# A change to a kernel

A Trainium2 kernel in raw Bass. Each change is traced through the code before it is run; then its result is given, and at the end why.

## The inputs

The reference program's inputs, by name, type and shape:

~~~text
x: float32 [256, 512]
src: int32 [4096]
dst: int32 [4096]
edge_weight: float32 [4096]
L0_gnn_weight: float32 [512, 512]
L0_gnn_bias: float32 [512]
L0_mix_Wq: float32 [512, 512]
L0_mix_bq: float32 [512]
L0_mix_Wk: float32 [512, 512]
L0_mix_bk: float32 [512]
L0_mix_Wv: float32 [512, 512]
L0_mix_bv: float32 [512]
L0_mix_Wp: float32 [512, 512]
L0_mix_bp: float32 [512]
L0_ffn_r_w1: float32 [512, 128]
L0_ffn_r_b1: float32 [128]
L0_ffn_r_w2: float32 [128, 3]
L0_ffn_r_b2: float32 [3]
L0_ffn_wq0: float32 [512, 512]
L0_ffn_wk0: float32 [512, 512]
L0_ffn_wv0: float32 [512, 512]
L0_ffn_wo0: float32 [512, 512]
L0_ffn_wq1: float32 [512, 512]
L0_ffn_wk1: float32 [512, 256]
L0_ffn_wv1: float32 [512, 256]
L0_ffn_wo1: float32 [512, 512]
L0_ffn_wq2: float32 [512, 512]
L0_ffn_wk2: float32 [512, 64]
L0_ffn_wv2: float32 [512, 64]
L0_ffn_wo2: float32 [512, 512]
L1_gnn_Wm: float32 [512, 256]
L1_gnn_bm: float32 [256]
L1_gnn_W1: float32 [512, 128]
L1_gnn_b1: float32 [128]
L1_gnn_gamma: float32 [128]
L1_gnn_beta: float32 [128]
L1_gnn_W2: float32 [128, 512]
L1_gnn_b2: float32 [512]
L1_mix_Wq: float32 [512, 512]
L1_mix_Wk: float32 [512, 512]
L1_mix_Wv: float32 [512, 512]
L1_mix_Wo: float32 [512, 512]
L1_mix_omega_q: float32 [64, 64]
L1_mix_omega_k: float32 [64, 64]
L1_ffn_router_w1: float32 [128, 512]
L1_ffn_router_b1: float32 [128]
L1_ffn_router_w2: float32 [8, 128]
L1_ffn_router_b2: float32 [8]
L1_ffn_norm_s_w: float32 [512]
L1_ffn_norm_s_b: float32 [512]
L1_ffn_norm_t_w: float32 [512]
L1_ffn_norm_t_b: float32 [512]
L1_ffn_sp_in_w: float32 [4, 1536, 512]
L1_ffn_sp_in_b: float32 [4, 1536]
L1_ffn_sp_out_w: float32 [4, 512, 512]
L1_ffn_sp_out_b: float32 [4, 512]
L1_ffn_tq_w: float32 [4, 512, 512]
L1_ffn_tq_b: float32 [4, 512]
L1_ffn_tk_w: float32 [4, 512, 512]
L1_ffn_tk_b: float32 [4, 512]
L1_ffn_tv_w: float32 [4, 512, 512]
L1_ffn_tv_b: float32 [4, 512]
L1_ffn_tp_w: float32 [4, 512, 512]
L1_ffn_tp_b: float32 [4, 512]
L1_ffn_cross_in_w: float32 [1536, 512]
L1_ffn_cross_in_b: float32 [1536]
L1_ffn_cross_out_w: float32 [512, 512]
L1_ffn_cross_out_b: float32 [512]
L1_ffn_norm_mlp_w: float32 [512]
L1_ffn_norm_mlp_b: float32 [512]
L1_ffn_mlp_w1: float32 [2048, 512]
L1_ffn_mlp_b1: float32 [2048]
L1_ffn_mlp_w2: float32 [512, 2048]
L1_ffn_mlp_b2: float32 [512]
~~~

## The kernel

This version passes the check below. Parts that the changes do not touch are left out, as marked.

~~~python
from contextlib import ExitStack
import numpy as np
import concourse.bass as bass
from concourse import mybir
ALU = mybir.AluOpType
ACT = mybir.ActivationFunctionType
AX = mybir.AxisListType
F32 = mybir.dt.float32
BF16 = mybir.dt.bfloat16
I32 = mybir.dt.int32
F32R = mybir.dt.float32r
P = 128
N = 256
D = 512
H = 8
NT = N // P
DC = D // P
HP = H // 2
# ... lines 19 to 28 left out
K0, K1 = 3, 4
SMALLEST = 2.0 ** -120
EPS = 1e-5
SCALE = 0.125
MASKED = -1e30
# ... lines 34 to 41 stand in the diff
PART = {"q": 0, "k": 1, "v": 2, "o": 3}
BIAS_ROWS = ["mix_v", "mix_k", "gnn", "mix_p", "graph_in", "graph_out", "sp_v", "tm_v", "cr_v", "cr_o", "down"]
ROW_BEFORE = {"mix_k": ["mix_v", "mix_k"], "mix_q": ["gnn", "mix_p"], "graph": ["graph_in", "graph_out"],
              "tm_v": ["tm_v"], "cr_v": ["cr_v"], "cr_o": ["cr_o"], "down_0": ["down"]}
STATIC_ROWS = [r for r in BIAS_ROWS if r not in ("sp_v", "tm_v")]
# ... lines 47 to 59 left out
def both(*names):
    return [f"{n}.{t}" for n in names for t in range(2)]
def by_half(name):
    return [f"{name}.{n}" for n in range(2 * NT)]
def attention_jobs(a):
    out = []
    for p in range(HP + 2):
        out += [f"{a}.s{h}" for h in pair_of(p)] + [f"{a}_v.1"][0:p == 1] + meanwhile(a, p) + [f"{a}.r0"][0:p == HP]
        out += [f"{a}.t{h}" for h in pair_of(p - 1)] + [f"{a}.r1"][0:p == HP]
    return out
JOBS = (["gateT"] + both("xT0", "mix_v", "mix_k", "mix_q", "gnn") + both("mix.kv")
        + by_half("mix.num") + ["cnt.late"] + both("mix.oT") + ["mix_p.0", "cntT", "mix_p.1"] + both("adj")
        + both("xT1") + ["r0.hid", "r0.out"] + both("ffn_q", "ffn_k") + ["ffn_v.0"]
# ... lines 73 to 80 stand in the diff
ROTATING = 6
IOTA_BANK, FIRST_ON_ALL = ROTATING - 1, JOBS.index("mix.kv.0")
def turns():
    first = FIRST_ON_ALL % (ROTATING - 1)
    order = [i % (ROTATING - 1) for i in range(FIRST_ON_ALL)]
# ... lines 86 to 114 left out
RING_AT, RING_WIDTH, RING_HOLDS = ring()
def loads_until(n):
    return sum(RING_HOLDS[m] is not None for m in range(n % RAW, n + 1, RAW))
# ... lines 118 to 123 left out
LN_IN0, LN_FFN, LN_IN1, LN_GRAPH, LN_X3, LN_Z, LN_MLP = range(7)
def build(nc, x, edges, gate, cols, rows, router_rows, routers, omegas, weights, ffn_w, sp_w, tm_w,
          sp_cols, tm_cols, sp_row, tm_row, out):
    with ExitStack() as ctx:
        def sb(name, shape, dt=F32):
            return ctx.enter_context(nc.sbuf_tensor(name, shape, dt))
        def sem(name):
            return ctx.enter_context(nc.semaphore(name))
# ... lines 132 to 135 left out
        X = sb("X", [P, NT, D])
        XN = sb("XN", [P, NT, D])
        ZN = sb("ZN", [P, NT, D])
# ... lines 139 to 144 left out
        OT = [sb(f"OT{i}", [P, DC, N], F32R) for i in range(2)]
        zT = [sb(f"zT{i}", [P, N], F32R) for i in range(2)]
        Q = sb("Q", [P, DC, N])
        K = sb("K", [P, DC, N])
        V = sb("V", [P, NT, HP, P + 1])
        O = sb("O", [P, NT, D])
# ... lines 151 to 164 left out
        ident = sb("ident", [P, P])
# ... lines 166 to 184 left out
        mv = sb("mv", [P, NT, 2])
        ve = sb("ve", [P, NT])
        rstd = sb("rstd", [P, NT])
# ... lines 188 to 198 left out
        pool_c = sb("pool_c", [P, DC])
        hid_c = sb("hid_c", [P, 1])
        r = sb("r", [1, 64])
        ridx = sb("ridx", [1, 4], I32)
# ... lines 203 to 209 left out
        graph_out = K[:, :, :].rearrange("p (t a) n -> p t (a n)", t=NT)
# ... lines 211 to 222 left out
        xsf = K
# ... lines 224 to 228 left out
        raw_loaded = [sem(f"raw_loaded{i}") for i in range(RAW)]
        high_done = sem("high_done")
        low_done = [sem("low_by_pool"), sem("low_by_vector")]
        high_taken = sem("high_taken")
        full_form = sem("full_form")
        split_high = sem("split_high")
        split_low = sem("split_low")
        q_high, q_low, k_high = sem("q_high"), sem("q_low"), sem("k_high")
        row_loaded = [sem(f"row_loaded{i}") for i in range(ROWS)]
        full = [sem(f"bank_full{i}") for i in range(ROTATING)]
        read = [sem(f"bank_read{i}") for i in range(ROTATING)]
        acc_full, acc_read = sem("acc_full"), sem("acc_read")
        x_loaded = [sem(f"x_loaded{t}") for t in range(NT)]
        edges_loaded, params_loaded = sem("edges_loaded"), sem("params_loaded")
        scol_loaded, tcol_loaded = sem("scol_loaded"), sem("tcol_loaded")
        consts = sem("consts")
        gate_max, gate_neg, gate_exp = sem("gate_max"), sem("gate_neg"), sem("gate_exp")
        hots_src, hots_src_by_vector = sem("hots_src"), sem("hots_src_by_vector")
        hots_dst, hots_weighted = sem("hots_dst"), sem("hots_weighted")
        weight_parts = sem("weight_parts")
        hots_plain, hots_scaled = sem("hots_plain"), sem("hots_scaled")
# ... lines 250 to 255 stand in the diff
        phi_in, phi_exp, phi_ready = sem("phi_in"), sem("phi_exp"), sem("phi_ready")
        score_max, sums_inverted = sem("score_max"), sem("sums_inverted")
        heads_high = sem("heads_high")
        heads_low = [sem("heads_low_by_vector"), sem("heads_low_by_pool")]
        logit_max, logit_exp, route_ready = sem("logit_max"), sem("logit_exp"), sem("route_ready")
        out_ready, out_stored = sem("out_ready"), sem("out_stored")
        dve_step = sem("dve_step")
        def bank(job):
            return banks[TURN[job][1]]
        def filled(eng, job):
            eng.wait_ge(full[TURN[job][1]], TURN[job][0] + 1)
        def stored(eng, job):
            eng.wait_ge(read[TURN[job][1]], TURN[job][0] + 1)
        def full_of(job):
            return full[TURN[job][1]]
        def read_of(job):
            return read[TURN[job][1]]
# ... lines 273 to 279 left out
        def raw(k, choice=None):
            at = RING_AT[k] % RAW
# ... lines 282 to 287 left out
        def high_out(eng, job):
            eng.wait_ge(high_taken, HIGH.index(job) + 1)
# ... lines 290 to 295 left out
        def hots_free(eng, g):
            if g >= 6:
                eng.wait_ge(phi_ready, 4)
# ... lines 299 to 306 left out
        def token(t):
            return slice(t * P, (t + 1) * P)
# ... lines 309 to 319 left out
        def _(sp):
# ... lines 321 to 335 left out
            def load_quarter(w, c, choice=0):
                family, part = (w.split("_") + [""])[:2]
# ... lines 338 to 357 left out
            for w in WEIGHTS:
                if w in CANDIDATES:
                    load_candidates(w)
                if w == "ffn_q":
                    sp.wait_ge(route_ready, 1)
                    index["ffn"] = nc.sync.value_load(ridx[0:1, 0:1], min_val=0, max_val=K0 - 1)
                if w == "sp_q":
                    sp.wait_ge(route_ready, 2)
# ... lines 366 to 388 left out
            for t in range(NT):
                sp.wait_ge(out_ready, t + 1)
                sp.dma_start(out[t * P:(t + 1) * P, :], ZN[:, t, :]).then_inc(out_stored, 16)
            sp.wait_ge(out_stored, 16 * NT)
        @block.tensor
        def _(pe):
            mm, transpose = nc.tensor.matmul, nc.tensor.transpose
            def take(job):
                turn, b = TURN[job]
                if turn:
                    pe.wait_ge(read[b], turn)
                return banks[b]
            def keep_warm(n, ps=acc[0]):
                for _ in range(n):
                    mm(ps[:, 0:P], ident[:, :], ident[:, :], start=True, stop=True)
            def three(out, lhs, rhs, first, last):
# ... lines 405 to 415 stand in the diff
                last.then_inc(full_of(f"{w}.{t}"), 1)
            def features_with_high(ps, w, src, j, cs, begin):
                for c in cs:
                    low_ready(pe, quarter(w, c))
                    for f in range(2):
                        for part in parts(quarter(w, c)):
                            mm(ps[:, f * N:(f + 1) * N], part[:, token(2 * (j % 2) + f)], src[0][:, c, :],
                               start=begin, stop=False, skip_group_check=True)
                            begin = False
# ... lines 425 to 432 left out
            def turn_tile(prefix, src, n, t):
                pe.wait_ge(ln_out, 2 * n + t + 1)
                ps = take(f"{prefix}.{t}")
                for c in range(DC):
                    last = transpose(ps[:, token(c)], src[:, t, token(c)], ident[:, :])
                last.then_inc(full_of(f"{prefix}.{t}"), 1)
# ... lines 439 to 441 left out
            def per_token(w, src, t, turned=None):
                if turned:
                    high_out(pe, f"{turned}.{t}")
                ps = take(f"{w}.{t}")
                with_high(ps, w, src, t)
                if turned:
                    stored(pe, f"{turned}.{t}")
                with_low(ps, w, src, t)
            LAG = 2
            def both_tiles(w, src):
                pss = [take(f"{w}.{t}") for t in range(NT)]
# ... lines 453 to 469 left out
            def routed_halves(w, src, high, low):
                pss = [take(f"{w}.{j}") for j in range(2)]
# ... lines 472 to 492 left out
            def projected(w, name):
                pss = [take(f"{w}.{t}") for t in range(NT)]
# ... lines 495 to 507 left out
            def per_feature(w, src, j, job=None, heads=None):
# ... lines 509 to 514 left out
                features_with_low(ps, w, src, j, range(DC)).then_inc(full_of(job or f"{w}.{j % 2}"), 1)
            def fresh_features(w, jobs, src, high, low):
                pss = [take(job) for job in jobs]
                for i in range(2):
                    high(i)
                    for j in range(2):
                        features_with_high(pss[j], w, src, j, (2 * i, 2 * i + 1), i == 0)
                for i in range(2):
                    low(i)
                    if i == 0:
                        for j in range(2):
# ... lines 526 to 541 stand in the diff
            def edge_group(g):
                if g in SOURCES_BY_VECTOR:
                    pe.wait_ge(hots_src_by_vector, SOURCES_BY_VECTOR.index(g) + 1)
                else:
                    pe.wait_ge(hots_src, EG * (g + 1))
                pe.wait_ge(hots_weighted, g + 1)
                h, _ = hots(g)
                for c in range(EG):
                    for t in range(NT):
                        last = mm(acc[t][:, :], h[:, c, 0, token(t)], h[:, c, 2:4, :], start=g == c == 0, stop=False,
                                  skip_group_check=True)
                last.then_inc(hots_used, 1)
            def late_counts():
# ... lines 555 to 563 left out
                last.then_inc(full_of("cnt.late"), 1)
# ... lines 565 to 574 left out
            def linear_sums(name, kphi, first):
                pe.wait_ge(phi_ready, first + 2)
                for i in range(2):
# ... lines 578 to 582 left out
                    last.then_inc(full_of(f"{name}.kv.{i}"), 1)
            def linear_products(name, qphi, first):
                pe.wait_ge(phi_ready, first + 4)
                for i in range(2):
                    stored(pe, f"{name}.kv.{i}")
                for n in range(2 * NT):
                    t, i = divmod(n, 2)
                    ps = take(f"{name}.num.{n}")
                    for k in range(2):
                        p = 2 * i + k
# ... lines 593 to 609 stand in the diff
                last.then_inc(full_of(f"r{n}.hid"), 1)
            def router_logits(n):
                stored(pe, f"r{n}.hid")
                ps = take(f"r{n}.out")
                a, b = COLS[f"r{n}_w2"]
                mm(ps[0:1, 0:b - a], hid_c[:, :], col[:, a:b], start=True, stop=True)\
                    .then_inc(full_of(f"r{n}.out"), 1)
            def attention(name, behind_scores):
                a, causal = ATTENTIONS.index(name), name == "tm"
                def scores(pair):
# ... lines 620 to 626 left out
                    pss = [take(f"{name}.s{h}") for h in pair]
# ... lines 628 to 630 left out
                    if not causal:
                        for t in range(NT):
                            at, last_tile = slice(t * N, (t + 1) * N), t == NT - 1
                            for q, k in ((0, 0), (0, 1), (1, 0)):
                                for i in range(2):
                                    last = mm(pss[i][:, at], halves_of(QR[q], token(t))[i],
                                              halves_of(KR[k], slice(None))[i], start=t == q == k == 0, stop=q == 1,
                                              skip_group_check=True)
                                    if last_tile and q == 1:
                                        last.then_inc(full_of(f"{name}.s{pair[i]}"), 1)
# ... lines 641 to 645 left out
                    for i in range(2):
# ... lines 647 to 649 left out
                        last.then_inc(full_of(f"{name}.s{pair[i]}"), 1)
# ... lines 651 to 656 left out
                def values(p):
# ... lines 658 to 662 left out
                    at = p % 2 * N
# ... lines 664 to 672 left out
                def spread_sums(j):
                    pe.wait_ge(sums_inverted, 2 * a + j + 1)
                    ps = take(f"{name}.r{j}")
                    for p in (2 * j, 2 * j + 1):
                        for t in range(NT):
                            at = p % 2 * N + t * P
# ... lines 679 to 713 left out
            for _ in both_tiles("mix_v", XT):
# ... lines 715 to 780 left out
            for t in range(NT):
                high_out(pe, f"xT2.{t}")
                for c in range(DC):
                    for i, part in enumerate(graph_w(c * N, N)):
                        mm(ps[:, t * N:(t + 1) * N], XT[0][:, c, token(t)], part, start=t == c == i == 0, stop=False,
                           skip_group_check=True)
# ... lines 787 to 800 left out
            for i, table in enumerate((attT, att)):
# ... lines 802 to 806 left out
                last.then_inc(full_of(f"g.msg.{i}"), 1)
# ... lines 808 to 815 left out
            last.then_inc(full_of("g.hid"), 1)
            for j in range(2):
                per_feature("per_q", XT, j)
            pe.wait_ge(ln_out, 2 * LN_GRAPH + 2)
# ... lines 820 to 822 left out
            last.then_inc(full_of("g.zT"), 1)
            for j in range(2):
                stored(pe, f"per_k.{j}")
            for job, lhs in (("kf", K), ("kn", ksq)):
                for t in range(NT):
# ... lines 828 to 834 left out
                    last.then_inc(full_of(f"per.{job}.{t}"), 1)
            for j in range(2):
                stored(pe, f"per_q.{j}")
            for job, rhs in (("qf", Q), ("qn", qsq)):
                for j in range(2):
# ... lines 840 to 843 left out
                    last.then_inc(full_of(f"per.{job}.{j}"), 1)
# ... lines 845 to 848 left out
            pe.wait_ge(graph_bias, 3)
            for t in range(NT):
                ps = take(f"g.out.{t}")
                three(ps[:, :], of(zT, slice(None), token(t)), graph_w(DC * (N + HID), D), True, False)
# ... lines 853 to 871 stand in the diff
                per_feature("sp_k", XT, j)
            per_token("sp_v", XT, 0)
            attention("sp", lambda: per_token("sp_v", XT, 1))
            per_feature("tm_k", XT2, 1)
            per_token("tm_v", XT2, 0)
# ... lines 877 to 893 left out
            for t in range(NT):
# ... lines 895 to 902 left out
                last.then_inc(full_of(f"down.{t}"), 1)
        @block.vector
        def _(dve):
            v = nc.vector
            steps = [0]
            def link(ins):
                steps[0] += 1
                ins.then_inc(dve_step, 1)
                dve.wait_ge(dve_step, steps[0])
# ... lines 912 to 915 left out
            def ln_stats(n, t, src, width=D):
                link(v.bn_stats(bn[:, t, :], src[:, t, 0:width]))
                link(v.bn_aggr(mv[:, t, :], bn[:, t, :]))
                v.tensor_scalar(ve[:, t:t + 1], mv[:, t, 1:2], EPS, None, ALU.add).then_inc(ln_var, 1)
            def ln_apply(n, t, src, dst, width=D):
                dve.wait_ge(ln_rstd, 2 * n + t + 1)
                v.tensor_scalar(dst[:, t, 0:width], src[:, t, 0:width], mv[:, t, 0:1], rstd[:, t:t + 1],
                                ALU.subtract, ALU.mult).then_inc(ln_out, 1)
# ... lines 924 to 946 left out
            def weight_low(w):
                for c in range(DC):
                    k = quarter(w, c)
                    if k in LOW_ON_VECTOR:
                        dve.wait_ge(high_done, k + 1)
                        hi, lo = parts(k)
                        v.tensor_tensor(lo, raw(k), hi.bitcast(F32), ALU.subtract).then_inc(low_done[1], 1)
            def turned_low(prefix, pair, t):
                job = f"{prefix}.{t}"
                high_out(dve, job)
                v.tensor_tensor(pair[1][:, :, token(t)], bank(job)[:, :].rearrange("p (c n) -> p c n", c=DC),
                                pair[0][:, :, token(t)].bitcast(F32), ALU.subtract).then_inc(read_of(job), 1)
# ... lines 959 to 967 left out
            def add_row(job, dst, name):
                filled(dve, job)
                v.tensor_tensor(dst, bank(job)[:, :], row_there(name), ALU.add).then_inc(read_of(job), 1)
# ... lines 971 to 973 left out
            def elu_out(u, dst):
                dve.wait_ge(phi_exp, u + 1)
                v.scalar_tensor_tensor(dst, PR[:, u, :], 0.0, PT[:, u, :], ALU.max, ALU.add).then_inc(phi_ready, 1)
            def diagonals(name):
                for i in range(2):
                    job = f"{name}.kv.{i}"
                    filled(dve, job)
                    pairs, sums = slice(2 * i, 2 * i + 2), bank(job)[:, 0:2 * (P + 1)].rearrange("p (h n) -> p h n", h=2)
                    for b in range(2):
                        s = slice(64 * b, 64 * b + 64)
                        v.tensor_copy(KV[s, pairs, P + b], sums[s, :, P])
                        last = v.tensor_copy(KV[s, pairs, s], sums[s, :, s])
# ... lines 986 to 993 stand in the diff
                    sums = bank(job)[:, 0:2 * (P + 2)].rearrange("p (k n) -> p k n", k=2)
                    inverse = den[:, t, 4 * i:4 * i + 4].rearrange("p (k b) -> p k b", k=2)
                    link(v.reciprocal(inverse, sums[:, :, P:P + 2]))
                    v.tensor_tensor(O[:, t, i * N:(i + 1) * N].rearrange("p (k b d) -> p k b d", k=2, b=2),
                                    sums[:, :, 0:P].rearrange("p k (b d) -> p k b d", b=2),
                                    inverse.unsqueeze(3).broadcast_to([P, 2, 2, 64]), ALU.mult).then_inc(read_of(job), 1)
            def pool_tile(job):
                filled(dve, job)
                return v.tensor_reduce(pool_t[:, int(job[-1]), :], bank(job)[:, :].rearrange("p (c n) -> p c n", c=DC),
# ... lines 1003 to 1009 stand in the diff
                grouped = lambda ap: ap.rearrange("p (g k) -> p g k", g=groups)
                filled(dve, f"r{n}.out")
# ... lines 1012 to 1019 stand in the diff
                link(v.tensor_reduce(r[:, 26:26 + groups], grouped(lg), AX.X, ALU.max))
                for i in range(groups):
                    last = v.scalar_tensor_tensor(hit[:, i * k:(i + 1) * k], lg[:, i * k:(i + 1) * k],
                                                  r[:, 26 + i:27 + i], desc[:, 4 - k:4], ALU.is_ge, ALU.mult)
                link(last)
                link(v.tensor_reduce(at, grouped(hit), AX.X, ALU.max))
                v.tensor_scalar(ridx[:, 2 * n:2 * n + groups], at, 1.0, -1.0, ALU.max, ALU.add).then_inc(route_ready, 1)
# ... lines 1027 to 1036 left out
            def attention(name, behind_scores, ahead_of_last=lambda: None, behind_probs=lambda: None):
                a, causal = ATTENTIONS.index(name), name == "tm"
                def invert_sums(j):
                    hs = slice(4 * j, 4 * j + 4)
                    stored(dve, f"{name}.s{4 * j + 3}")
                    link(v.reciprocal(rprob[:, :, hs].rearrange("p t h -> p h t"), psum_[:, hs, :]))
                    v.tensor_copy(spread(j).rearrange("p t (h n) -> p t h n", n=64),
                                  rprob[:, :, hs].unsqueeze(3).broadcast_to([P, NT, 4, 64])).then_inc(sums_inverted, 1)
                for p in range(HP + 1):
                    for h in pair_of(p):
                        filled(dve, f"{name}.s{h}")
                        ps = bank(f"{name}.s{h}")
                        if causal:
                            v.tensor_reduce(nmax[:, h, 0:1], ps[:, 0:P], AX.X, ALU.max, negate=True)
                            v.tensor_reduce(nmax[:, h, 1:2], ps[:, N:2 * N], AX.X, ALU.max, negate=True)\
                                .then_inc(score_max, 1)
                        else:
                            v.tensor_reduce(nmax[:, h, :], ps[:, :].rearrange("p (t n) -> p t n", t=NT), AX.X, ALU.max,
                                            negate=True).then_inc(score_max, 1)
                    if p == 1:
                        behind_scores()
                    if p == HP - 1:
                        invert_sums(0)
                    if p == HP:
                        ahead_of_last()
                    for h in pair_of(p - 1):
                        w = 3 * P if causal else 4 * P
                        filled(dve, f"{name}.t{h}")
                        v.tensor_copy(PT[:, h % 4, 0:w], bank(f"{name}.t{h}")[:, 0:w]).then_inc(read_of(f"{name}.t{h}"), 1)
                        if h == H - 2:
                            invert_sums(1)
                behind_probs()
                for j in range(2):
                    dve.wait_ge(acc_full, 2 * a + j + 1)
                    stored(dve, f"{name}.r{j}")
                    v.tensor_tensor(O[:, j, :], acc[j][:, :], O[:, j, :], ALU.mult).then_inc(acc_read, 1)
                if name in LOWS_BY_VECTOR:
                    for j in range(2):
                        dve.wait_ge(heads_high, 2 * a + j + 1)
                        v.scalar_tensor_tensor(by_pairs(OT[1], j), O[:, j, :], 1.0, by_pairs(OT[0], j).bitcast(F32),
                                               ALU.mult, ALU.subtract).then_inc(heads_low[0], 1)
            def add_to_x(job):
                t = int(job[-1])
                filled(dve, job)
                v.tensor_tensor(X[:, t, :], bank(job)[:, :], X[:, t, :], ALU.add).then_inc(read_of(job), 1)
                stored(dve, job)
# ... lines 1083 to 1100 left out
            def scale_shift(job, dst, j, w, b):
                filled(dve, job)
                for f in range(2):
                    c = 2 * j + f
                    last = v.tensor_scalar(dst[:, c, :], bank(job)[:, f * N:(f + 1) * N], column(w, c), column(b, c),
                                           ALU.mult, ALU.add)
                return last
# ... lines 1108 to 1143 left out
            for t in range(NT):
                job = f"mix_k.{t}"
                filled(dve, job)
                v.tensor_tensor(PR[:, t, :], bank(job)[:, :], row_there("mix_k"), ALU.add).then_inc(read_of(job), 1)
# ... lines 1148 to 1162 left out
            for j in range(2):
                elu_out(2 + j, qphi_m[:, 2 * j:2 * j + 2, :].rearrange("p c n -> p (c n)"))
            plain_hots(6)
            source_hots(4)
            dve.wait_ge(consts, ALL_CONSTS)
# ... lines 1168 to 1174 stand in the diff
            stored(dve, "cnt.late")
            for t in range(NT):
                last = v.scalar_tensor_tensor(cnt[:, t, :], acc[t][:, 0:N], 0.0, cnt[:, t, :], ALU.is_gt, ALU.max)
            last.then_inc(acc_read, 1)
            dve.wait_ge(acc_read, 1)
# ... lines 1180 to 1189 left out
            v.tensor_reduce(deg[:, :], adj[:, :, :], AX.X, ALU.add).then_inc(deg_ready, 1)
# ... lines 1191 to 1208 left out
            for t in range(NT):
                pool_tile(f"xT1.{t}").then_inc(pool_read, 1)
            dve.wait_ge(pool_read, NT)
# ... lines 1212 to 1251 left out
            v.tensor_tensor(mfeat, bank("g.feat")[:, :].rearrange("p (t n) -> p t n", t=NT),
                            brow[:, 0:N].unsqueeze(1).broadcast_to([P, NT, N]), ALU.add).then_inc(read_of("g.feat"), 1)
# ... lines 1254 to 1259 left out
            v.tensor_copy(V[:, 1, :, 0:P], by_pair(bank("per_v.1")[:, :])).then_inc(read_of("per_v.1"), 1)
            filled(dve, "g.hid")
            v.tensor_tensor(hgr, bank("g.hid")[:, 0:N].rearrange("p (t n) -> p t n", t=NT),
                            brow[:, N:N + HID].unsqueeze(1).broadcast_to([P, NT, HID]), ALU.add)\
                .then_inc(read_of("g.hid"), 1)
# ... lines 1265 to 1283 left out
            def exp_out(u, dst):
                dve.wait_ge(phi_exp, 4 + u + 1)
                if u < 2:
                    ins = v.scalar_tensor_tensor(by_head(dst), PT[:, u, 0:H].unsqueeze(2).broadcast_to([P, H, 64]), 1e-8,
                                                 by_head(PR[:, u, :]), ALU.max, ALU.mult)
                else:
                    ins = v.scalar_tensor_tensor(dst, PT[:, u, :], 1e-8, PR[:, u, :], ALU.max, ALU.mult)
                ins.then_inc(phi_ready, 1)
            exp_in(0, "per.kf.0", "per.kn.0")
            exp_in(1, "per.kf.1", "per.kn.1")
            for t in range(NT):
                exp_out(t, kphi_p[:, t, :])
            exp_in(2, "per.qf.0", "per.qn.0")
            exp_in(3, "per.qf.1", "per.qn.1")
# ... lines 1298 to 1325 stand in the diff
            for j in range(2):
                low_of(XT, chunks(xsf, j), j, 1 + j).then_inc(split_low, 1)
                scale_shift(f"xT3.{j}", xtf, j, "nt_w", "nt_b").then_inc(read_of(f"xT3.{j}"), 1)
            weight_low("sp_k")
# ... lines 1330 to 1368 left out
            for t in range(NT):
                job = f"cr_o.{t}"
                filled(dve, job)
                v.tensor_tensor(XN[:, t, :], bank(job)[:, :], XN[:, t, :], ALU.add).then_inc(read_of(job), 1)
                stored(dve, job)
                ln_stats(LN_MLP, t, XN)
            for t in range(NT):
                ln_apply(LN_MLP, t, XN, ZN)
            scale_shift("xT4.1", xsf, 1, "nm_w", "nm_b").then_inc(full_form, 1)
            dve.wait_ge(split_high, 9)
            scale_shift("xT4.0", xsf, 0, "nm_w", "nm_b").then_inc(full_form, 1)
# ... lines 1380 to 1385 stand in the diff
                stored(dve, f"up.{j}")
                link(v.tensor_copy(chunks(G[0], j), gf[j % 4]))
                v.tensor_tensor(chunks(G[1], j), gf[j % 4], chunks(G[0], j).bitcast(F32), ALU.subtract)\
                    .then_inc(split_low, 1)
            for t in range(NT):
                job = f"down.{t}"
                filled(dve, job)
                v.tensor_tensor(ZN[:, t, :], bank(job)[:, :], X[:, t, :], ALU.add).then_inc(out_ready, 1)
        @block.scalar
        def _(act):
            s = nc.scalar
            def round_quarter(k, choice=None):
# ... lines 1398 to 1402 left out
                s.copy(parts(k)[0], raw(k, choice)).then_inc(high_done, 1)
            def weight_high(w, cs=range(DC), choice=None):
                for c in cs:
                    round_quarter(quarter(w, c), choice)
# ... lines 1407 to 1441 left out
            def attention(name, *meanwhile):
                a, causal = ATTENTIONS.index(name), name == "tm"
                quarters = [quarter(w, c) for w in meanwhile for c in range(DC)]
                for h in range(H):
                    act.wait_ge(score_max, H * a + h + 1)
                    if h >= 4:
                        filled(act, f"{name}.t{h - 4}")
                    for t in range(NT):
                        keys = P if causal and t == 0 else N
                        last = s.activation(PR[:, h % 4, t * N:t * N + keys], bank(f"{name}.s{h}")[:, t * N:t * N + keys],
                                            ACT.Exp, bias=nmax[:, h, t:t + 1], accum_out=psum_[:, h, t:t + 1])
                    last.then_inc(read_of(f"{name}.s{h}"), 1)
                    if name == "tm" and h == H - 1:
                        spatial_high()
                    for n in QUARTERS_BEHIND[h]:
                        round_quarter(quarters[n])
                if a:
                    lows_there(act, ATTENTIONS[a - 1], 1)
                for j in range(2):
                    job = f"{name}.r{j}"
                    filled(act, job)
                    s.copy(O[:, j, :], bank(job)[:, :]).then_inc(read_of(job), 1)
                for j in range(2):
                    act.wait_ge(acc_read, 1 + NT * a + j + 1)
                    s.copy(by_pairs(OT[0], j), O[:, j, :]).then_inc(heads_high, 1)
# ... lines 1467 to 1526 left out
            s.activation(hid_c[:, :], bank("r0.hid")[:, 0:1], ACT.Relu, bias=column("r0_b1"), scale=1.0 / N)\
                .then_inc(read_of("r0.hid"), 1)
            act.wait_ge(logit_max, 1)
            s.activation(r[:, 8:8 + K0], r[:, 0:K0], ACT.Exp, bias=r[:, 32:33], accum_out=r[:, 34:35]).then_inc(logit_exp, 1)
            act.wait_ge(route_ready, 1)
# ... lines 1532 to 1538 left out
            for j in range(2):
                filled(act, f"ffn_q.{j}")
                s.activation(QR[0][:, 2 * j:2 * j + 2, :].rearrange("p c n -> p (c n)"), bank(f"ffn_q.{j}")[:, :], ACT.Copy,
                             scale=SCALE).then_inc(q_high, 1)
            for j in range(2):
                filled(act, f"ffn_k.{j}")
# ... lines 1545 to 1553 stand in the diff
            turned_high("xT2", XT, [1])
            take_whole("per_v.0", V[:, 0, :, 0:P], by_pair)
            for j in range(2):
                scaled(f"per_k.{j}", K, j, ksq)
            for i in range(2):
# ... lines 1559 to 1564 stand in the diff
                performer_exp(u, job)
            act.wait_ge(att_ready, 1)
            for t in range(NT):
# ... lines 1568 to 1575 stand in the diff
            act.wait_ge(logit_max, 2)
            s.activation(r[:, 8:8 + 2 * K1], r[:, 0:2 * K1], ACT.Exp, bias=r[:, 32:33], accum_out=r[:, 34:35])\
                .then_inc(logit_exp, 1)
            for j in range(2):
                filled(act, f"xT3.{j}")
                if j == 1:
# ... lines 1582 to 1592 stand in the diff
                s.copy(XT2[0][:, 2 * j:2 * j + 2, :], xtf[:, 2 * j:2 * j + 2, :]).then_inc(split_high, 1)
            weight_high("sp_v")
            query_high("sp")
            weight_high("tm_q")
            act.wait_ge(scol_loaded, 16)
# ... lines 1598 to 1601 left out
            for j in range(2):
                filled(act, f"tm_k.{j}")
                shifted(f"tm_k.{j}", K, lambda c: tcol[:, DC + c:DC + c + 1], j).then_inc(read_of(f"tm_k.{j}"), 1)
# ... lines 1605 to 1608 left out
            for j in range(2):
                stored(act, f"tm_o.{j}")
                s.copy(TM[0][:, 2 * j:2 * j + 2, :], tmf[:, 2 * j:2 * j + 2, :]).then_inc(split_high, 1)
# ... lines 1612 to 1616 left out
            for j in range(2):
                filled(act, f"xT4.{j}")
                if j == 1:
                    act.wait_ge(full_form, 3)
# ... lines 1621 to 1634 left out
        def _(pool):
# ... lines 1636 to 1650 left out
            def weight_low(w, choice=None):
                for c in range(DC):
                    k = quarter(w, c)
                    if k in LOW_ON_POOL:
                        pool.wait_ge(high_done, k + 1)
                        hi, lo = parts(k)
                        g.tensor_tensor(lo, raw(k, choice), hi.bitcast(F32), ALU.subtract).then_inc(low_done[0], 1)
                        low_ready(pool, k)
# ... lines 1659 to 1678 left out
            pool.wait_ge(ln_out, 2 * LN_IN0 + 2)
# ... lines 1680 to 1697 left out
            for i, name in enumerate(("gnn", "mix_p")):
                slot = BIAS_ROWS.index(name)
                pool.wait_ge(row_loaded[slot % ROWS], 16 * (slot // ROWS + 1))
                for t in range(NT):
                    g.tensor_tensor(X[:, t, :], X[:, t, :], row(name), ALU.add).then_inc(biases_added, 1)
                    pool.wait_ge(biases_added, NT * i + t + 1)
            pool.wait_ge(hots_plain, 1)
            weight_low("mix_p")
            pool.wait_ge(deg_ready, 1)
            g.tensor_tensor(dinv[:, :], deg[:, :], half[:, :], ALU.pow).then_inc(dinv_ready, 1)
            pool.wait_ge(dinv_ready, 1)
            rsqrt(LN_FFN)
# ... lines 1710 to 1719 stand in the diff
            pool.wait_ge(row_loaded[slot % ROWS], 16 * (slot // ROWS + 1))
            filled(pool, "g.hid")
            g.tensor_scalar(ones, ident[0:1, :], 0.0, 1.0, ALU.mult, ALU.add).then_inc(graph_bias, 1)
            g.tensor_copy(bias_parts[0], row("graph_out")[0:1, :]).then_inc(graph_bias, 1)
# ... lines 1724 to 1731 stand in the diff
            weight_low("sp_q", g.value_load(ridx[0:1, 2:3], min_val=0, max_val=K1 - 1))
            pool.wait_ge(low_done[1], LOW_ON_VECTOR.index(quarter("sp_k", DC - 1)) + 1)
            for w in ("sp_v", "tm_q", "tm_k", "tm_v", "sp_o"):
                weight_low(w)
# ... lines 1736 to 1742 left out
            pool.wait_ge(ln_out, 2 * LN_MLP + 2)
# ... lines 1744 to 1750 left out
def kernel(**inputs):
# ... lines 1752 to 1755 left out
    def heads(w):
        kv = w.shape[1] // 64
# ... lines 1758 to 1761 left out
    for j, part in enumerate("qkv"):
# ... lines 1763 to 1811 left out
~~~

## The check

Each version is built for the chip and then run in the instruction-level simulator with its race detector on. The run must end, and the outputs must be finite and agree with the reference within bounds. A version can fail by a data race, a semaphore race, a deadlock, NaN or inf, wrong values, a read of memory that it has not written, or a refusal by the build. The simulator fills memory that was never written with NaN and refuses most reads of bytes that still belong to an earlier tile.

## Change 1, to the kernel above

~~~diff
--- before.py
+++ after.py
@@ -34,8 +34,8 @@
 RAW = 19
 SPLIT = 4
 ROWS = 4
-WEIGHTS = (["mix_v", "mix_k", "mix_q", "gnn", "mix_p", "ffn_q", "ffn_k", "ffn_v", "ffn_o", "graph",
-            "per_v", "per_k", "per_q", "per_o", "sp_q", "sp_k", "sp_v", "tm_q", "tm_k", "tm_v",
+WEIGHTS = (["mix_v", "mix_k", "mix_q", "gnn", "mix_p", "ffn_q", "ffn_k", "ffn_v", "ffn_o", "per_v",
+            "graph", "per_k", "per_q", "per_o", "sp_q", "sp_k", "sp_v", "tm_q", "tm_k", "tm_v",
             "sp_o", "cr_q", "tm_o", "cr_k", "cr_v", "cr_o"]
            + [f"up_{i}" for i in range(4)] + [f"down_{i}" for i in range(4)])
 STATIC = [w for w in WEIGHTS if w.split("_")[0] not in ("ffn", "sp", "tm")]
@@ -73,8 +73,8 @@
         + attention_jobs("ffn") + both("ffn_o")
         + ["attT", "xT2.0", "g.feat", "per_v.0", "xT2.1"] + both("per_k", "g.msg") + ["per_v.1", "g.hid"] + both("per_q")
         + ["g.zT"] + both("per.kf", "per.kn", "per.qf", "per.qn")
-        + both("per.kv", "g.out") + by_half("per.num") + both("per.oT", "per_o")
-        + both("r1.xT") + ["r1.hid", "r1.out"] + both("xT3", "sp_q", "sp_k") + ["sp_v.0"]
+        + both("per.kv", "g.out") + by_half("per.num") + ["per_o.0", "per.oT.0", "per_o.1", "per.oT.1"]
+        + ["r1.sum"] + both("xT3") + ["r1.hid", "r1.out"] + both("sp_q", "sp_k") + ["sp_v.0"]
         + attention_jobs("sp") + ["tm_k.1"] + ["tm_v.0"] + attention_jobs("tm")
         + both("cr_q", "tm_o", "cr_k") + ["cr_v.0"] + attention_jobs("cr")
         + both("cr_o", "xT4") + [f"up.{j}" for j in range(FC // 2)] + both("down"))
@@ -250,6 +250,7 @@
         hots_used, sums_full = sem("hots_used"), sem("sums_full")
         dst_ready, late_sums, pool_read = sem("dst_ready"), sem("late_sums"), sem("pool_read")
         ln_var, ln_rstd, ln_out = sem("ln_var"), sem("ln_rstd"), sem("ln_out")
+        x_graph = sem("x_graph")
         biases_added, graph_bias = sem("biases_added"), sem("graph_bias")
         deg_ready, dinv_ready = sem("deg_ready"), sem("dinv_ready")
         adj_ready, att_ready = sem("adj_ready"), sem("att_ready")
@@ -405,11 +406,11 @@
                 mm(out, lhs[0], rhs[0], start=first, stop=False)
                 mm(out, lhs[0], rhs[1], start=False, stop=False)
                 return mm(out, lhs[1], rhs[0], start=False, stop=last)
-            def with_high(ps, w, src, t):
+            def with_high(ps, w, src, t, begin=True):
                 for c in range(DC):
                     low_ready(pe, quarter(w, c))
                     for i, part in enumerate(parts(quarter(w, c))):
-                        mm(ps[:, :], src[0][:, c, token(t)], part, start=c == i == 0, stop=False)
+                        mm(ps[:, :], src[0][:, c, token(t)], part, start=begin and c == i == 0, stop=False)
             def with_low(ps, w, src, t):
                 for c in range(DC):
                     last = mm(ps[:, :], src[1][:, c, token(t)], parts(quarter(w, c))[0], start=False, stop=c == DC - 1)
@@ -526,16 +527,18 @@
                             features_with_low(pss[j], w, src, j, (0, 1))
                 for j in range(2):
                     features_with_low(pss[j], w, src, j, (2, 3)).then_inc(full_of(jobs[j]), 1)
+            def turn_chunks(prefix, pss, src, n, t):
+                pe.wait_ge(ln_out, 2 * n + t + 1)
+                for j in range(2):
+                    for f in range(2):
+                        at = f * N + t * P
+                        last = transpose(pss[j][:, at:at + P], src[:, t, token(2 * j + f)], ident[:, :])
+                    if t == NT - 1:
+                        last.then_inc(full_of(f"{prefix}.{j}"), 1)
             def two_chunks(prefix, src, n):
                 pss = [take(f"{prefix}.{j}") for j in range(2)]
                 for t in range(NT):
-                    pe.wait_ge(ln_out, 2 * n + t + 1)
-                    for j in range(2):
-                        for f in range(2):
-                            at = f * N + t * P
-                            last = transpose(pss[j][:, at:at + P], src[:, t, token(2 * j + f)], ident[:, :])
-                        if t == NT - 1:
-                            last.then_inc(full_of(f"{prefix}.{j}"), 1)
+                    turn_chunks(prefix, pss, src, n, t)
             def graph_w(at, n):
                 i = WEIGHTS.index("graph") % SPLIT
                 return [part[:, i, at // D, at % D:at % D + n] for part in (wh, wl)]
@@ -593,17 +596,22 @@
                         last = mm(ps[:, k * (P + 2):(k + 1) * (P + 2)], qphi[:, p, token(t)], KV[:, p, :], start=True,
                                   stop=True)
                     last.then_inc(full_of(f"{name}.num.{n}"), 1)
+            def turn_heads(name, t):
+                ps = take(f"{name}.oT.{t}")
+                for i in range(2):
+                    stored(pe, f"{name}.num.{2 * t + i}")
+                for c in range(DC):
+                    last = transpose(ps[:, token(c)], O[:, t, token(c)], ident[:, :])
+                last.then_inc(full_of(f"{name}.oT.{t}"), 1)
             def heads_to_features(name):
                 for t in range(NT):
-                    ps = take(f"{name}.oT.{t}")
-                    for i in range(2):
-                        stored(pe, f"{name}.num.{2 * t + i}")
-                    for c in range(DC):
-                        last = transpose(ps[:, token(c)], O[:, t, token(c)], ident[:, :])
-                    last.then_inc(full_of(f"{name}.oT.{t}"), 1)
+                    turn_heads(name, t)
             def router_hidden(n):
                 pe.wait_ge(params_loaded, 16 * 7)
-                pe.wait_ge(pool_read, 3 + n)
+                if n == 0:
+                    pe.wait_ge(pool_read, 3)
+                else:
+                    stored(pe, "r1.sum")
                 ps = take(f"r{n}.hid")
                 for c in range(DC):
                     last = mm(ps[:, 0:1], router_w[:, n, token(c)], pool_c[:, c:c + 1], start=c == 0, stop=c == DC - 1)
@@ -853,19 +861,32 @@
                 mm(ps[:, :], ones, bias_parts[0], start=False, stop=False)
                 mm(ps[:, :], ones, bias_parts[1], start=False, stop=True).then_inc(full_of(f"g.out.{t}"), 1)
             linear_products("per", qphi_p, 4)
-            heads_to_features("per")
-            for t in range(NT):
-                per_token("per_o", OT, t, "per.oT")
-            keep_warm(10)
-            turn_tile("r1.xT", XN, LN_X3, 0)
-            keep_warm(2)
-            turn_tile("r1.xT", XN, LN_X3, 1)
-            keep_warm(4)
+            pss = []
+            for t in range(NT):
+                pe.wait_ge(x_graph, t + 1)
+                pss.append(take(f"per_o.{t}"))
+                mm(pss[t][:, :], ident[:, :], X[:, t, :], start=True, stop=False)
+                turn_heads("per", t)
+            for t in range(NT):
+                high_out(pe, f"per.oT.{t}")
+                with_high(pss[t], "per_o", OT, t, begin=False)
+                stored(pe, f"per.oT.{t}")
+                with_low(pss[t], "per_o", OT, t)
+            keep_warm(8)
+            sums = take("r1.sum")
+            for t in range(NT):
+                pe.wait_ge(ln_out, 2 * LN_X3 + t + 1)
+                for c in range(DC):
+                    last = mm(sums[:, c:c + 1], XN[:, t, token(c)], V[:, 0, 0, P:P + 1], start=t == c == 0,
+                              stop=t == NT - 1, skip_group_check=True)
+                if t == 0:
+                    keep_warm(2)
+            last.then_inc(full_of("r1.sum"), 1)
+            turned = [take(f"xT3.{j}") for j in range(2)]
+            turn_chunks("xT3", turned, ZN, LN_Z, 0)
             router_hidden(1)
-            keep_warm(2)
+            turn_chunks("xT3", turned, ZN, LN_Z, 1)
             router_logits(1)
-            keep_warm(4)
-            two_chunks("xT3", ZN, LN_Z)
             keep_warm(8)
             routed_halves("sp_q", XT, lambda i: pe.wait_ge(split_high, 1 + i), lambda i: pe.wait_ge(split_low, 2 + i))
             for j in range(2):
@@ -986,8 +1007,8 @@
                     last.then_inc(read_of(job), 1)
             def by_head(ap):
                 return ap.rearrange("p (h d) -> p h d", h=H)
-            def linear_out(name):
-                for n in range(2 * NT):
+            def linear_out(name, t):
+                for n in (2 * t, 2 * t + 1):
                     t, i = divmod(n, 2)
                     job = f"{name}.num.{n}"
                     filled(dve, job)
@@ -1003,7 +1024,7 @@
                                        AX.X, ALU.add)
             def pooled():
                 v.tensor_tensor(pool_c[:, :], pool_t[:, 0, :], pool_t[:, 1, :], ALU.add).then_inc(pool_read, 1)
-            def route(n, k, groups):
+            def route(n, k, groups, behind_max=lambda: None):
                 w = k * groups
                 a, b = (0, K0) if n == 0 else (K0, K0 + 2 * K1)
                 lg, pr, hit, at = r[:, 0:w], r[:, 8:8 + w], r[:, 16:16 + w], r[:, 24:24 + groups]
@@ -1012,8 +1033,7 @@
                 v.tensor_tensor(lg, bank(f"r{n}.out")[0:1, 0:w], rrow[:, a:b], ALU.add).then_inc(read_of(f"r{n}.out"), 1)
                 stored(dve, f"r{n}.out")
                 v.tensor_reduce(r[:, 32:33], lg, AX.X, ALU.max, negate=True).then_inc(logit_max, 1)
-                if n == 1:
-                    ln_apply(LN_Z, 1, XN, ZN)
+                behind_max()
                 dve.wait_ge(logit_exp, n + 1)
                 link(v.reciprocal(r[:, 33:34], r[:, 34:35]))
                 link(v.tensor_scalar(lg, pr, r[:, 33:34], None, ALU.mult))
@@ -1168,7 +1188,8 @@
             diagonals("mix")
             for g in PLAIN_ORDER[1:]:
                 plain_hots(g)
-            linear_out("mix")
+            for t in range(NT):
+                linear_out("mix", t)
             filled(dve, "cnt.late")
             v.tensor_scalar(cnt.rearrange("p t n -> p (t n)"), bank("cnt.late")[:, :], 1.0, None, ALU.min)\
                 .then_inc(read_of("cnt.late"), 1)
@@ -1298,28 +1319,28 @@
             exp_out(2, qphi_p[:, 0:2, :].rearrange("p c n -> p (c n)"))
             diagonals("per")
             exp_out(3, qphi_p[:, 2:4, :].rearrange("p c n -> p (c n)"))
-            for t in range(NT):
+            def add_graph(t):
                 stored(dve, f"g.out.{t}")
-                last = v.tensor_tensor(X[:, t, :], X[:, t, :], graph_out[:, t, :], ALU.add)
-            link(last)
-            linear_out("per")
+                v.tensor_tensor(X[:, t, :], X[:, t, :], graph_out[:, t, :], ALU.add).then_inc(x_graph, 1)
+            add_graph(0)
+            linear_out("per", 0)
+            add_graph(1)
+            linear_out("per", 1)
             for t in range(NT):
                 turned_low("per.oT", OT, t)
             for t in range(NT):
-                add_to_x(f"per_o.{t}")
-                ln_stats(LN_X3, t, X)
-            for t in range(NT):
-                ln_apply(LN_X3, t, X, XN)
-            for t in range(NT):
-                job = f"r1.xT.{t}"
-                pool_tile(job).then_inc(read_of(job), 1)
-                stored(dve, job)
-            pooled()
-            for t in range(NT):
-                ln_stats(LN_Z, t, XN)
-            ln_apply(LN_Z, 0, XN, ZN)
-            route(1, K1, 2)
-            scale_shift("xT3.1", xsf, 1, "ns_w", "ns_b").then_inc(full_form, 1)
+                filled(dve, f"per_o.{t}")
+                ln_stats(LN_X3, t, bank(f"per_o.{t}")[:, :].unsqueeze(1).broadcast_to([P, NT, D]))
+            def normed_variance(t):
+                link(v.tensor_scalar(ve[:, t:t + 1], mv[:, t, 1:2], rstd[:, t:t + 1], rstd[:, t:t + 1], ALU.mult, ALU.mult))
+                v.tensor_scalar(ve[:, t:t + 1], ve[:, t:t + 1], EPS, None, ALU.add).then_inc(ln_var, 1)
+            for t in range(NT):
+                ln_apply(LN_X3, t, bank(f"per_o.{t}")[:, :].unsqueeze(1).broadcast_to([P, NT, D]), XN)
+                normed_variance(t)
+            for t in range(NT):
+                dve.wait_ge(ln_rstd, 2 * LN_Z + t + 1)
+                v.tensor_scalar(ZN[:, t, :], XN[:, t, :], rstd[:, t:t + 1], None, ALU.mult).then_inc(ln_out, 1)
+            route(1, K1, 2, lambda: scale_shift("xT3.1", xsf, 1, "ns_w", "ns_b").then_inc(full_form, 1))
             dve.wait_ge(split_high, 1)
             scale_shift("xT3.0", xsf, 0, "ns_w", "ns_b").then_inc(full_form, 1)
             dve.wait_ge(full_form, 2)
@@ -1380,6 +1401,8 @@
             dve.wait_ge(full_form, 4)
             for j in range(2):
                 low_of(XT, chunks(xsf, j), j, 9 + j).then_inc(read_of(f"xT4.{j}"), 1)
+            for t in range(NT):
+                stored(dve, f"per_o.{t}")
             for other in (XN[:, :, :], row_there("down").unsqueeze(1).broadcast_to([P, NT, D])):
                 link(v.tensor_tensor(X[:, :, :], X[:, :, :], other, ALU.add))
             for j in range(FC // 2):
@@ -1545,9 +1568,9 @@
                 s.copy(KR[0][:, 2 * j:2 * j + 2, :].rearrange("p c n -> p (c n)"), bank(f"ffn_k.{j}")[:, :])\
                     .then_inc(k_high, 1)
             weight_high("ffn_o")
-            weight_high("graph")
+            weight_high("per_v")
             take_whole("ffn_v.0", V[:, 0, :, 0:P], by_pair)
-            attention("ffn", "per_v", "per_k")
+            attention("ffn", "graph", "per_k")
             take_whole("attT", attT[:, :, :].rearrange("p t n -> p (t n)"))
             turned_high("xT2", XT, [0])
             weight_high("per_q")
@@ -1559,6 +1582,7 @@
                 job = f"g.msg.{i}"
                 filled(act, job)
                 s.copy(msg[0][:, 2 * i:2 * i + 2, :].rearrange("p c n -> p (c n)"), bank(job)[:, :]).then_inc(high_taken, 1)
+            weight_high("per_o")
             for j in range(2):
                 scaled(f"per_q.{j}", Q, j, qsq)
             for u, job in enumerate(both("per.kn", "per.qn")):
@@ -1568,8 +1592,12 @@
                 job = f"g.out.{t}"
                 filled(act, job)
                 s.activation(graph_out[:, t, :], bank(job)[:, :], ACT.Relu, scale=valid[:, t:t + 1]).then_inc(read_of(job), 1)
-            weight_high("per_o")
             turned_high("per.oT", OT)
+            for t in range(NT):
+                act.wait_ge(ln_out, 2 * LN_X3 + t + 1)
+                s.copy(X[:, t, :], bank(f"per_o.{t}")[:, :]).then_inc(read_of(f"per_o.{t}"), 1)
+            filled(act, "r1.sum")
+            s.copy(pool_c[:, :], bank("r1.sum")[:, 0:DC]).then_inc(read_of("r1.sum"), 1)
             filled(act, "r1.hid")
             s.activation(hid_c[:, :], bank("r1.hid")[:, 0:1], ACT.Gelu, bias=column("r1_b1"),
                          scale=1.0 / N).then_inc(read_of("r1.hid"), 1)
@@ -1582,11 +1610,8 @@
                     act.wait_ge(full_form, 1)
                 shifted(f"xT3.{j}", XT[0], lambda c: column("ns_b", c), j, lambda c: column("ns_w", c))\
                     .then_inc(split_high, 1)
-                if j == 0:
-                    act.wait_ge(route_ready, 2)
-                    choice = s.value_load(ridx[0:1, 2:3], min_val=0, max_val=K1 - 1)
-                    weight_high("sp_q", range(2), choice)
-            weight_high("sp_q", range(2, DC), choice)
+            act.wait_ge(route_ready, 2)
+            weight_high("sp_q", choice=s.value_load(ridx[0:1, 2:3], min_val=0, max_val=K1 - 1))
             weight_high("sp_k")
             for j in range(2):
                 stored(act, f"xT3.{j}")
@@ -1710,10 +1735,10 @@
             pool.wait_ge(route_ready, 1)
             weight_low("ffn_q", g.value_load(ridx[0:1, 0:1], min_val=0, max_val=K0 - 1))
             pool.wait_ge(low_done[1], LOW_ON_VECTOR.index(quarter("ffn_k", DC - 1)) + 1)
-            for w in ("ffn_v", "ffn_o", "graph", "per_v"):
+            for w in ("ffn_v", "ffn_o", "per_v", "graph"):
                 weight_low(w)
             rsqrt(LN_IN1)
-            for w in ("per_k", "per_q"):
+            for w in ("per_k", "per_q", "per_o"):
                 weight_low(w)
             rsqrt(LN_GRAPH)
             slot = BIAS_ROWS.index("graph_out")
@@ -1724,8 +1749,6 @@
             pool.wait_ge(graph_bias, 2)
             g.tensor_tensor(bias_parts[1], row("graph_out")[0:1, :], bias_parts[0].bitcast(F32), ALU.subtract)\
                 .then_inc(graph_bias, 1)
-            pool.wait_ge(phi_ready, 8)
-            weight_low("per_o")
             rsqrt(LN_X3)
             rsqrt(LN_Z)
             pool.wait_ge(route_ready, 2)
~~~

### Trace

1. The hunks in order.
- `WEIGHTS`: `per_v` is now 9 and `graph` 10. With `SPLIT = 4`, `per_v` sits in slot 1 and `graph` in slot 2.
- `JOBS`: `per_o.0, per.oT.0, per_o.1, per.oT.1, r1.sum, xT3.0, xT3.1, r1.hid, r1.out`.
- A new semaphore, `x_graph`.
- `with_high` gets `begin`. `turn_chunks` and `turn_heads` are split out of existing loops.
- `router_hidden(1)` waits for the read of `r1.sum`.
- PE tail: X enters the `per_o` banks through an identity matmul, `r1.sum` is a matmul, and the `xT3` turns are interleaved with the router.
- DVE: `linear_out` per tile, `behind_max`, `add_graph`, LN_X3 from PSUM, LN_Z from a derived variance, and late waits before X.
- ACT: `per_v`/`graph` order, early `per_o`, the X copy, the `pool_c` copy, later `sp_q`.
- Pool: new order of lows; the `phi_ready` wait is dropped.

2. Bank rotation. PE takes `per_o.0`, `per.oT.0`, `per_o.1`, `per.oT.1`, `r1.sum`, `xT3.0`, `xT3.1`, `r1.hid`, `r1.out`, exactly the order of `JOBS`. With six banks:
- `per_o.0` follows `g.out.0`, and `per.oT.0` follows `g.out.1`.
- `per_o.1` follows `per.num.0`, and `per.oT.1` follows `per.num.1`.
- `xT3.1` follows `per_o.0`, and `r1.out` follows `per_o.1`.

Can `xT3.1` wait for ever? Its bank is released by the ACT copy after `ln_out` 9, which needs DVE, Pool and the already issued `per_o` matmuls, and no later PE work. It closes. `sp_k.0` now needs the read of `xT3.0`. That follows `split_high`, not any `sp_k` result, so it closes as well.

3. The accumulation in `per_o`. `mm(pss[t][:, :], ident[:, :], X[:, t, :], start=True, stop=False)` writes 512 fp32 columns, one bank. Then `with_high(..., begin=False)` has `start` false for every c, and `with_low` stops at c=3. Does anything clear the written bits between? `turn_heads` transposes go to the separate `per.oT` bank. The Trainium skill (PSUM page) says `first_mm` clears only the bank it writes, so X remains as the seed. The seed passes through PE, which that page asks for. X is written by `add_graph(t)` with `x_graph`, and PE waits `t + 1`: 1, then 2. Both operands are F32, as in `keep_warm`.

4. `linear_out("per", 0)` uses n = 0, 1 and trip 1 uses 2, 3. `turn_heads` t waits for reads 2t and 2t+1, so O[:, t] is written before it is turned. `mix` calls both tiles in the old order.

5. LN_X3. DVE waits for `per_o.0` full, and `bn_stats` reads `src[:, 0, 0:512]` of a broadcast view: one PSUM input, legal. `ln_var` reaches 9 and 10, since LN_X3 is 4. `ln_apply` waits `ln_rstd` 9 and 10 and raises `ln_out` to 9 and 10. ACT copies `per_o.t` only after `ln_out` 9+t, so DVE and ACT do not meet in one bank: ACT is in `per_o.0` while DVE may be in `per_o.1`.

6. `normed_variance(t)` makes var·rstd²+EPS. XN has zero mean, so that is its variance plus EPS, and `ZN = XN * rstd` is right. Can Pool overwrite `rstd` while DVE needs it? `ln_var` 11 comes after `ln_apply(…,0)` and both steps of `normed_variance(0)`. If `rsqrt` works per tile, it touches only column 0. If it waits for both tiles, `ln_var` 12 follows everything. The first write of `ve` is linked before the second reads it, and `ve` is overwritten only after the matching `ln_rstd`. XN is read after `ln_rstd` 11, which follows a linked DVE instruction behind the XN write. The body of `rsqrt` is left out.

7. Pooling. For c=0,t=0 `start` clears the bits of the whole bank. c=1..3 at t=0 overwrite clear columns; t=1 adds in all four. The result is the sum over tokens with features on partitions, the layout `pool_c` needs. Column `V[:, 0, 0, P]` must be one. Its initial write is left out, but `diagonals` takes `sums[s, :, P]` as the key sums, which agrees with ones there, and the printed V copies write only `0:P`. ACT copies `pool_c` and increments the read of `r1.sum`; PE waits for it. The old `pool_read` count reaches 3 for router 0: two tiles plus `pooled`.

8. Router and `xT3`. PE: `xT3` tile 0, hidden, `xT3` tile 1, logits. DVE: both ZN tiles, `logit_max` 2, `scale_shift` of `xT3.1` (`full_form` 1), then the wait for `logit_exp` 2. ACT: exp, `xT3.0` (`split_high` 1), wait `full_form` 1, `xT3.1`, then `route_ready` 2. No leg waits on a later one of its own. On `xT3.0`, DVE waits for `split_high` 1 after ACT; on `xT3.1`, ACT waits for `full_form` 1. Bank conflicts are closed. `xsf` shares K with `graph_out`, but `add_graph` precedes it on DVE, with linked DVE instructions in between.

9. X later. ACT writes X after `ln_out` 9 and 10, which follow PE's identity reads. DVE's next printed touch of X is the final sum, after `stored(dve, "per_o.t")` for both tiles. Those read counts stay true once met. The removed `link(last)` guarded `add_to_x`, which went too.

10. Weight order. `high_done` runs 36–39 for `per_v`, 40–43 for `graph`, then `per_k`; ACT emits them in that order, and Pool's list agrees. `graph` (slot 2) is next replaced by `sp_q` (14), after ACT itself has seen `g.out.1` full.

11. `per_o` (13) now replaces `per_v` (9) in slot 1, and ACT does it right after the `g.msg` copies. PE computes `per_v.1` after `g.msg`. Does anything hold ACT until `per_v.1` is full? Printed lines around the call do not. The lines in `round_quarter` before `s.copy(parts(k)[0], ...)` are left out; they are where the wait for a slot's last reader would stand. The verdict cannot rest on its absence. If it waits for `per_v.1`, is there a cycle? `per_v.1` takes the bank of `per_v.0`, which ACT read earlier, so no.

12. Pool's `per_o` lows precede `rsqrt(LN_GRAPH)`. They wait for ACT's highs, which need at most `per_v.1`. LN_GRAPH depends on `g.hid`, later on PE, so there is no cycle. The dropped `phi_ready` 8 wait is covered for slot 1 by `high_done`.

13. Weighing. No printed line shows a fault. The riskiest new access is ACT's rounding of `per_o` over the slot of `per_v`, whose closing wait would stand in the unprinted part of `round_quarter`; the next is the X seed, closed by `x_graph`. If anything fails, a race on that weight slot is likeliest. The forecast is a pass.

Verdict before the run: it passes the check (chance of passing: 75 in 100).

### Result

The version passed the check. It also gave the right result on a Trainium2 chip.

## Why change 1 passed

A near version deadlocked:

~~~text
DeadlockException: Deadlock detected!
simulate(): machine quiescent with 18 timeline(s) still parked — deadlock:
  core 0 I-1979: parked on SemWait { wait: SyncWait { sync_type: semaphore, id: 140, ant_name: Some("bank_read1"), wait_mode: sem_ge_imm, wait_value: Some(16), wait_reg: None }, receive_overhead_ns: 12 }
  core 0 I-3911: parked on SemWait { wait: SyncWait { sync_type: semaphore, id: 138, ant_name: Some("bank_full5"), wait_mode: sem_ge_imm, wait_value: Some(15), wait_reg: None }, receive_overhead_ns: 7 }
[cut]
~~~

From that version to this one:

~~~diff
--- before.py
+++ after.py
@@ -609,5 +609,8 @@
             def router_hidden(n):
                 pe.wait_ge(params_loaded, 16 * 7)
-                pe.wait_ge(pool_read, 3 + n)
+                if n == 0:
+                    pe.wait_ge(pool_read, 3)
+                else:
+                    stored(pe, "r1.sum")
                 ps = take(f"r{n}.hid")
                 for c in range(DC):
@@ -1595,5 +1598,5 @@
                 s.copy(X[:, t, :], bank(f"per_o.{t}")[:, :]).then_inc(read_of(f"per_o.{t}"), 1)
             filled(act, "r1.sum")
-            s.copy(pool_c[:, :], bank("r1.sum")[:, 0:DC]).then_inc(pool_read, 1)
+            s.copy(pool_c[:, :], bank("r1.sum")[:, 0:DC]).then_inc(read_of("r1.sum"), 1)
             filled(act, "r1.hid")
             s.activation(hid_c[:, :], bank("r1.hid")[:, 0:1], ACT.Gelu, bias=column("r1_b1"),
~~~

The easiest place to break is the bank that `r1.sum` occupies. A rotating bank is reused only when `take` sees its count: `pe.wait_ge(read[b], turn)`. Every job in `JOBS` whose bank is taken again must therefore raise its own bank's read count once. That rule comes from the code. Here ACT's copy ends in `.then_inc(read_of("r1.sum"), 1)`, and `router_hidden(1)` waits by `stored(pe, "r1.sum")`. The one increment both frees the bank and reports that `pool_c` is written.

In the near version the same copy raised `pool_read`. Router 1 could still start, since its wait was `pool_read` 3 + 1 = 4, but the bank's read count stayed one short. With plain six-way rotation, the next job in that bank is `sp_q.1`, six places after `r1.sum`. `routed_halves("sp_q", ...)` takes both banks before any of its matmuls. The message shows I-1979 parked on `bank_read1` for 16, likely this PE wait. I-3911, parked on `bank_full5` for 15, is likely an engine waiting for a result that PE never reaches. The message names neither the engine nor the job, and part of `turns()` is left out. The chip run gave the right result for this version; the near version on a chip is not run.

The trace in hindsight. The forecast was right. Step 7 decided it: "ACT copies `pool_c` and increments the read of `r1.sum`; PE waits for it". It does not follow that count to `sp_q.1`, the next user of the bank, and step 2 follows `xT3.1` and `sp_k.0` but not this one.

Step 10 is false in "`high_done` runs 36–39 for `per_v`, 40–43 for `graph`". Those are quarter indices; the printed wait is `k + 1`, so the values are 37–40 and 41–44. The order it concludes still holds.

Steps 11 and 12 rested on the left-out part of `round_quarter`, step 6 on the body of `rsqrt`, and step 7 on the ones in `V`. The pass settles these for the simulator; the chip result shows correct output in its run.

To carry over. When a PSUM job is added to a rotating bank list, check that its last reader raises that bank's own read count, and find the next job in the same bank that waits for it; a different semaphore may satisfy the data's consumer yet leave the bank taken.
